# A change to a kernel

A Trainium2 kernel in Tile for eight cores. Each change is traced through the code before it is run; then its result is given, and at the end why.

## The inputs

From the reference program:

~~~python
kernel_name = 'mk_conv_seq_d2_conv_nchw96_r2_2b335a'
~~~

The reference program's inputs, by name, type and shape, before any split over the cores:

~~~text
x: bfloat16 [8, 48, 112, 112]
L0_conv_norm1_g: bfloat16 [48]
L0_conv_norm1_b: bfloat16 [48]
L0_conv_qkv_w: bfloat16 [48, 144]
L0_conv_qkv_b: bfloat16 [144]
L0_conv_proj_w: bfloat16 [48, 48]
L0_conv_proj_b: bfloat16 [48]
L0_conv_rel_bias_table: bfloat16 [169, 3]
L0_conv_norm2_g: bfloat16 [48]
L0_conv_norm2_b: bfloat16 [48]
L0_conv_fc1_w: bfloat16 [48, 192]
L0_conv_fc1_b: bfloat16 [192]
L0_conv_fc2_w: bfloat16 [192, 48]
L0_conv_fc2_b: bfloat16 [48]
L1_conv_dw_w: bfloat16 [48, 1, 7, 7]
L1_conv_dw_b: bfloat16 [48]
L1_conv_ln_g: bfloat16 [48]
L1_conv_ln_b: bfloat16 [48]
L1_conv_w1: bfloat16 [192, 48]
L1_conv_b1: bfloat16 [192]
L1_conv_grn_g: bfloat16 [192]
L1_conv_grn_b: bfloat16 [192]
L1_conv_w2: bfloat16 [48, 192]
L1_conv_b2: bfloat16 [48]
~~~

## The kernel

This version passes the check below.

~~~python
import numpy as np
import ml_dtypes
from contextlib import ExitStack
from concourse import mybir, bass
from concourse.ap import AP
from concourse.libnrt import PhysicalAddress, get_dma_mask_from_physical, logical_to_physical_core_id
BF = mybir.dt.bfloat16
F32 = mybir.dt.float32
ALU = mybir.AluOpType
ACTF = mybir.ActivationFunctionType
NB = ml_dtypes.bfloat16
HW = 12544
HALF = 6272
P = 112
def input_shard_spec():
    return {"x": (("core_a", "core_b", "hbm"), None, None, None)}
def _consts():
    c = {}
    c["ident"] = np.eye(128, dtype=NB)
    fl = np.zeros((128, 128), NB)
    for o in (0, 64):
        for m in range(49):
            fl[48 - m, o + m] = 1
    c["flip"] = fl
    cb = np.zeros((112, 112), np.float32)
    for o in (0, 64):
        cb[o:o + 48, o:o + 48] = np.eye(48) - 1.0 / 48
    c["cblk"] = cb
    du = np.zeros((48, 112), NB)
    du[:, 0:48] = np.eye(48)
    du[:, 64:112] = np.eye(48)
    c["dupI"] = du
    s48 = np.zeros((1, 112), NB)
    s48[0, 48] = 1
    c["sel48"] = s48
    mk = np.zeros((112, 2), np.float32)
    mk[0:49, 0] = 1
    mk[48, 1] = 1
    mk[64:112, 1] = 1
    c["mab"] = mk
    hi = np.zeros((112, 2), NB)
    hi[0:48, 0] = 1
    hi[64:112, 1] = 1
    c["halfind"] = hi
    hm = np.zeros((112, 3), np.float32)
    for o in (0, 64):
        for h in range(3):
            hm[o + 16 * h:o + 16 * h + 16, h] = 1
    c["hmask"] = hm
    om = np.zeros((128, 3, 128), NB)
    for r0 in (0, 64):
        for h in range(3):
            om[r0:r0 + 49, h, r0 + 16 * h:r0 + 16 * h + 16] = 1
        om[r0:r0 + 49, 0, r0 + 48:r0 + 64] = 1
    c["onesm"] = om
    big = np.zeros((42, 14, 120), NB)
    for ho in range(14):
        for cc in range(6):
            for dy in range(7):
                big[cc * 7 + dy, ho, cc * 20 + ho + dy] = 1
    c["big"] = big
    dm = np.zeros((42, 6), np.float32)
    for cc in range(6):
        dm[cc * 7:cc * 7 + 7, cc] = 1
    c["dmask"] = dm
    ds = np.zeros((128, 128), np.float32)
    for p in range(128):
        ds[p % 64, p] = 1
        ds[p % 64 + 64, p] = 1
    c["dupsel"] = ds
    c["ones"] = np.ones((128, 128), np.float32)
    packs = {}
    for name, keys, dt in (("pb", ("ident", "halfind", "dupI", "sel48", "flip", "onesm"), NB), ("pf", ("cblk", "hmask", "mab", "dmask", "dupsel", "ones"), np.float32)):
        w, offs = 0, {}
        for k in keys:
            offs[k] = (w, c[k].shape)
            w += int(np.prod(c[k].shape[1:]))
        t = np.zeros((128, w), dt)
        for k in keys:
            o, sh = offs[k]
            t[0:sh[0], o:o + int(np.prod(sh[1:]))] = c[k].reshape(sh[0], -1)
        packs[name] = (t, offs)
    packs["big"] = (c["big"].reshape(42, -1), None)
    z = np.zeros((48, HALF), NB)
    z[47] = 1
    packs["zeros"] = (z, None)
    return packs
    return c
def kernel(tc, ins, outs):
    nc = tc.nc
    ctx = ExitStack()
    with ctx:
        _body(tc, nc, ctx, ins, outs)
def _body(tc, nc, ctx, ins, outs):
    ctx.enter_context(nc.allow_non_contiguous_dma(reason="small parameter layouts"))
    ctx.enter_context(nc.allow_low_precision(reason="bf16 activations"))
    PK = _consts()
    C = {k: nc.inline_tensor(v[0], name="c_" + k) for k, v in PK.items()}
    main = ctx.enter_context(tc.tile_pool(name="main", bufs=1))
    xf = ins["x"][:, :, :, :].rearrange("b c h w -> (b c) (h w)")
    nc.scalar.preload_act_table_set("natural_log_exp_and_others")
    def mt(shape, dt, name):
        return main.tile(shape, dt, name=name)
    def col(ap):
        return ap.rearrange("(c o) -> c o", o=1)
    xs = mt([128, HALF], BF, "xs")
    cpb = mt([128, PK["pb"][0].shape[1]], BF, "cpb")
    nc.scalar.dma_start(out=cpb[:], in_=C["pb"][:, :])
    def xload(a, b):
        nc.sync.dma_start(out=xs[0:48, a * 112:b * 112], in_=xf[:, (3 + a) * 112:(3 + b) * 112])
        if b < 56:
            nc.sync.dma_start(out=xs[64:112, a * 112:b * 112], in_=xf[:, (59 + a) * 112:(59 + b) * 112])
        else:
            nc.sync.dma_start(out=xs[64:112, a * 112:53 * 112], in_=xf[:, (59 + a) * 112:112 * 112])
            nc.sync.dma_start(out=xs[64:112, 53 * 112:HALF], in_=xf[:, 0:336])
    xload(49, 56)
    cpf = mt([128, PK["pf"][0].shape[1]], F32, "cpf")
    def const(pk, t, key):
        o, sh = PK[pk][1][key]
        v = t[0:sh[0], o:o + int(np.prod(sh[1:]))]
        return v.rearrange("p (a b) -> p a b", a=sh[1]) if len(sh) == 3 else v
    halfind, ident, dupI, sel48, flip, onesm = (const("pb", cpb, k) for k in ("halfind", "ident", "dupI", "sel48", "flip", "onesm"))
    cblk, hmask, mab, dmask, dupsel, ones = (const("pf", cpf, k) for k in ("cblk", "hmask", "mab", "dmask", "dupsel", "ones"))
    V = mt([48, 16], BF, "V")
    nc.vector.memset(V[:], 0.0)
    vcol = {}
    def vload(src, name, eng=nc.scalar):
        i = len(vcol)
        vcol[name] = i
        eng.dma_start(out=V[:, i:i + 1], in_=col(src))
    def wload(src, n, name, eng=nc.scalar):
        t = mt([48, n], BF, name)
        eng.dma_start(out=t[:], in_=src)
        return t
    wraw = wload(ins["L0_conv_qkv_w"][:, :], 144, "wraw")
    nc.scalar.dma_start(out=cpf[:], in_=C["pf"][:, :])
    nc.scalar.dma_start(out=xs[48:49, :], in_=C["zeros"][47:48, :])
    nc.scalar.dma_start(out=xs[49:64, :], in_=C["zeros"][0:15, :])
    vload(ins["L0_conv_norm1_g"][:], "g1", nc.sync)
    vload(ins["L0_conv_norm1_b"][:], "b1", nc.sync)
    brow = mt([1, 3, 192], BF, "brow")
    nc.sync.dma_start(out=brow[:, 0, 0:144], in_=ins["L0_conv_qkv_b"][:].rearrange("(o n) -> o n", o=1))
    xload(0, 7)
    vload(ins["L0_conv_qkv_b"][96:144], "bv", nc.sync)
    vload(ins["L0_conv_proj_b"][:], "pb", nc.sync)
    wpr = wload(ins["L0_conv_proj_w"][:, :], 48, "wpr", nc.sync)
    for a in (7, 21, 35):
        xload(a, a + 14)
    biasT = mt([49, 147], BF, "biasT")
    tabT = nc.dram_tensor("tabT", [3, 169], BF)
    nc.gpsimd.dma_start(out=tabT[:, :], in_=ins["L0_conv_rel_bias_table"][:, :].rearrange("k h -> h k"))
    x1 = mt([128, HALF], BF, "x1")
    arena = mt([128, 24576], BF, "arena")
    xnw = arena[0:P, 0:6272].rearrange("p (w n) -> p w n", n=49)
    kb = [arena[0:P, 8192 + 2048 * i:10240 + 2048 * i].rearrange("p (w n) -> p w n", n=128) for i in range(2)]
    vb = [arena[:, 12288 + 6144 * i:18432 + 6144 * i].rearrange("p (w h n) -> p w h n", h=3, n=128) for i in range(2)]
    zt = mt([128, 1], BF, "zt")
    nc.vector.memset(zt[:], 0.0)
    nc.gpsimd.memset(arena[0:P, 8192:10240], 0.0)
    _bias_gather(nc, main, biasT, tabT)
    nc.gpsimd.memset(arena[0:P, 10240:12288], 0.0)
    nc.vector.memset(arena[:, 12288:18432], 0.0)
    nc.scalar.copy(arena[:, 18432:24576], AP(zt[:].tensor, zt[:].offset, [list(zt[:].ap[0]), [0, 6144]]))
    mhalf = mt([128, 14], F32, "mhalf")
    nc.gpsimd.memset(mhalf[:], -0.5)
    phalf = mt([128, 2], F32, "phalf")
    nc.gpsimd.memset(phalf[:], 0.5)
    late = ExitStack()
    mid = late.enter_context(tc.tile_pool(name="mid", bufs=1))
    work = late.enter_context(tc.tile_pool(name="work", bufs=2))
    PS = {}
    def ps1(tag="m"):
        return PS["a"].tile([128, 512], F32, name="ps_" + tag, tag=tag, bufs={"m": 4, "s": 2, "o": 2}[tag])
    def ps2():
        return ps1().rearrange("p (a b) -> p a b", a=1)
    PS["a"] = ctx.enter_context(tc.tile_pool(name="psa", bufs=1, space=bass.MemoryType.PSUM))
    def split2(ap):
        return ap.rearrange("p (a b) -> p a b", a=2)
    def vdup(names, tname):
        i, n = vcol[names[0]], len(names)
        pt = ps2()
        nc.tensor.matmul(pt[0:P, 0, 0:n], dupI, V[:, i:i + n], start=True, stop=True)
        t = mt([P, n], F32, tname)
        nc.vector.tensor_copy(t[:], pt[0:P, 0, 0:n])
        return {k: t[:, j:j + 1] for j, k in enumerate(names)}
    def vraw(name):
        return V[:, vcol[name]:vcol[name] + 1]
    def centered(w, g, n, name, b, k):
        bsel = mt([48, P], BF, name + "_bs")
        nc.vector.memset(bsel[:], 0.0)
        nc.vector.tensor_copy(bsel[:, 48:49], b)
        wg = mt([P, n], F32, name + "_wg")
        pd = ps2()
        nc.tensor.matmul(pd[0:P, 0, 0:n], dupI, w, start=True, stop=True)
        nc.vector.tensor_scalar(wg[:], pd[0:P, 0, 0:n], g, None, ALU.mult)
        pe = ps2()
        nc.tensor.matmul(pe[0:P, 0, 0:n], cblk, wg[:], start=True, stop=False)
        nc.tensor.matmul(pe[0:P, 0, 0:n], bsel[:], w, start=False, stop=False)
        nc.tensor.matmul(pe[0:P, 0, 0:n], sel48, brow[:, k, 0:n], start=False, stop=True)
        return pe
    def blk(name, m=128):
        t = mt([P, m], BF, name)
        nc.vector.memset(t[:], 0.0)
        return t
    def wbias(w_dup_ap, b, extra, name, mul=1.0):
        n = extra.shape[0]
        pt = ps2()
        m = w_dup_ap.shape[1]
        for o in range(0, 128, m):
            nc.tensor.matmul(pt[o:o + m, 0, 0:1], w_dup_ap, b, start=True, stop=True)
        o = mt([n, 1], F32, name)
        nc.vector.tensor_tensor(o[:], pt[0:n, 0, 0:1], extra, ALU.add)
        if mul != 1.0:
            nc.vector.tensor_scalar(o[:], o[:], mul, None, ALU.mult)
        return o
    VD = vdup(["g1", "b1", "bv", "pb"], "VD")
    pt = centered(wraw[:], VD["g1"], 144, "w1", vraw("b1"), 0)
    wq = blk("wq")
    wk = blk("wk")
    wv = blk("wv", 48)
    for o, k in ((0, 0), (64, 1)):
        s = slice(o, o + 48)
        nc.vector.tensor_scalar(wq[:, o:o + 48], pt[0:P, 0, 0:48], mab[:, k:k + 1], 0.25, ALU.mult, ALU.mult)
        nc.vector.tensor_copy(wk[s, o:o + 48], pt[s, 0, 48:96])
        nc.vector.tensor_copy(wv[s, :], pt[s, 0, 96:144])
    wp = blk("wp")
    pwp = ps2()
    nc.tensor.matmul(pwp[0:P, 0, 0:48], dupI, wpr[:], start=True, stop=True)
    for o in (0, 64):
        nc.vector.tensor_copy(wp[o:o + 48, o:o + 48], pwp[o:o + 48, 0, 0:48])
    ptv = ps2()
    nc.tensor.matmul(ptv[0:48, 0, 0:1], wraw[:, 96:144], vraw("b1"), start=True, stop=True)
    bv = mt([48, 1], BF, "bv")
    nc.vector.tensor_tensor(bv[:], ptv[0:48, 0, 0:1], VD["bv"][0:48, :], ALU.add)
    pb = wbias(wp[0:48, 0:64], bv[:], VD["pb"], "pb")
    expb = mt([128, 147], BF, "expb")
    def bias_prep():
        pbx = ps2()
        nc.tensor.matmul(pbx[:, 0, 0:147], flip[0:49, :], biasT[:], start=True, stop=True)
        nc.scalar.activation(expb[:], pbx[:, 0, 0:147], ACTF.Exp)
    counter = [0]
    def uid():
        counter[0] += 1
        return counter[0]
    def ln_sq(t, i):
        sqt = work.tile([P, 784], BF, name="sqt", bufs=3)
        nc.vector.tensor_tensor(sqt[:], t[0:P, 784 * i:784 * i + 784], t[0:P, 784 * i:784 * i + 784], ALU.mult)
        return sqt
    def ln_st(t, i, sqt):
        a = 784 * i
        pst = ps1()
        for j in range(7):
            m = 128 if j < 6 else 112
            nc.tensor.matmul(pst[0:m, 2 * j:2 * j + 2], t[0:P, a + 112 * j:a + 112 * j + m], halfind, start=True, stop=True)
            nc.tensor.matmul(pst[0:m, 14 + 2 * j:16 + 2 * j], sqt[:, 112 * j:112 * j + m], halfind, start=True, stop=True)
        return pst
    def ln_var(pst, eps):
        mm = work.tile([112, 14], F32, name="mm", bufs=4)
        nc.scalar.activation(mm[:], pst[0:112, 0:14], ACTF.Square, scale=1.0 / 48)
        var = work.tile([112, 14], F32, name="var", bufs=4)
        nc.vector.scalar_tensor_tensor(var[:], pst[0:112, 14:28], 1.0 / 48, mm[:], ALU.mult, ALU.subtract)
        nc.vector.tensor_scalar(var[:], var[:], 0.0, eps, ALU.max, ALU.add)
        return var
    def ln_rs(var, on_act):
        rs = mt([112, 14], BF, f"rs{uid()}")
        if on_act:
            nc.scalar.activation(var[:], var[:], ACTF.Ln)
            nc.scalar.activation(rs[:], var[:], ACTF.Exp, scale=-0.5)
        else:
            nc.gpsimd.tensor_tensor(rs[:], var[:], mhalf[0:112, :], ALU.pow)
        return rs
    rsbs = [mt([112, 14, 64], BF, f"rsb{k}") for k in range(3)]
    for r in rsbs:
        nc.gpsimd.memset(r[:], 0.0)
        nc.gpsimd.memset(r[:, 0:14:2, 48:49], 1.0)
    rcount = [0]
    def ln_x(rs):
        r = rsbs[rcount[0] % 3]
        rcount[0] += 1
        nc.gpsimd.tensor_copy(r[:, :, 0:48], rep(rs[:], 2, 48))
        return r
    def ln_rows(out, rsb, r0, nr):
        for j in range(nr):
            nc.tensor.matmul(out[:, 112 * j:112 * j + 112], rsb[:, 2 * (r0 + j):2 * (r0 + j) + 2, :].rearrange("p a b -> p (a b)"),
                             ident[0:112, 0:112], start=True, stop=True)
    wdw = mt([42, 8, 7], BF, "wdw")
    nc.sync.dma_start(out=wdw[:], in_=ins["L1_conv_dw_w"][:, :, :, :].rearrange("(g c) o y x -> (c o y) g x", c=6))
    bigc = mid.tile([42, 14, 120], BF, name="bigc")
    nc.sync.dma_start(out=bigc[:], in_=C["big"][:, :].rearrange("p (a b) -> p a b", a=14))
    wsel = mid.tile([42, 6, 8, 7], BF, name="wsel")
    dwbf = mt([84, 8], F32, "dwbf")
    def wsel_prep():
        for cc in range(6):
            nc.vector.tensor_scalar(wsel[:, cc, :, :], wdw[:], dmask[:, cc:cc + 1], None, ALU.mult)
        nc.vector.tensor_copy(dwbf[:], dwb[:])
    Tw = mid.tile([120, 56, 84], BF, name="Tw")
    def tw_prep(ho, eng):
        pt = ps1()
        nc.tensor.matmul(pt[0:120, 0:336], bigc[:, ho, :], wsel[:].rearrange("p c g x -> p (c g x)"), start=True, stop=True)
        dst = Tw[:].rearrange("p k (c o) -> p c k o", c=6)[:, :, :, ho]
        eng(dst, pt[0:120, 0:336].rearrange("p (c k) -> p c k", c=6))
    dwb = mt([84, 8], BF, "dwb")
    _load_dwb(nc, dwb, ins["L1_conv_dw_b"])
    def mlp_in(w, g, b, k, name):
        pt = centered(w, g, 192, name, b, k)
        wc = mt([P, 3, 128], BF, name + "_c")
        for T in range(2):
            nc.vector.tensor_scalar(wc[:, T, :], pt[0:P, 0, 0:128], mab[:, T:T + 1], None, ALU.mult)
            nc.vector.tensor_scalar(wc[:, 2, 64 * T:64 * T + 64], pt[0:P, 0, 128:192], mab[:, T:T + 1], None, ALU.mult)
        return wc
    def load_fb(src, name, eng=nc.sync):
        a = mt([128, 1], BF, name + "a")
        b = mt([128, 1], BF, name + "b")
        eng.dma_start(out=a[:], in_=col(src[0:128]))
        s2 = src[128:192]
        eng.dma_start(out=b[0:64, :], in_=col(s2))
        eng.dma_start(out=b[64:128, :], in_=col(s2))
        return a[:], b[:]
    w1r = wload(ins["L0_conv_fc1_w"][:, :], 192, "w1r", nc.sync)
    vload(ins["L0_conv_norm2_g"][:], "g2", nc.sync)
    vload(ins["L0_conv_norm2_b"][:], "b2", nc.sync)
    vload(ins["L0_conv_fc2_b"][:], "fb2", nc.sync)
    nc.sync.dma_start(out=brow[:, 1, :], in_=ins["L0_conv_fc1_b"][:].rearrange("(o n) -> o n", o=1))
    w2a = mt([128, 3, 128], BF, "w2a")
    nc.vector.memset(w2a[:], 0.0)
    nc.sync.dma_start(out=w2a[:, 0, 0:48], in_=ins["L0_conv_fc2_w"][0:128, :])
    nc.sync.dma_start(out=w2a[:, 1, 64:112], in_=ins["L0_conv_fc2_w"][0:128, :])
    nc.sync.dma_start(out=w2a[0:64, 2, 0:48], in_=ins["L0_conv_fc2_w"][128:192, :])
    nc.sync.dma_start(out=w2a[64:128, 2, 64:112], in_=ins["L0_conv_fc2_w"][128:192, :])
    L = {}
    def w_prep1():
        vd = vdup(["g2", "b2", "fb2"], "VD2")
        L[0] = mlp_in(w1r[:], vd["g2"], vraw("b2"), 1, "m0")
        L["fb2"] = vd["fb2"]
    w1n = mt([128, 2, 48], BF, "w1n")
    nc.sync.dma_start(out=w1n[:, 0, :], in_=ins["L1_conv_w1"][0:128, :])
    nc.sync.dma_start(out=w1n[0:64, 1, :], in_=ins["L1_conv_w1"][128:192, :])
    w1t = mt([48, 192], BF, "w1t")
    vload(ins["L1_conv_ln_g"][:], "lg", nc.sync)
    vload(ins["L1_conv_ln_b"][:], "lb", nc.sync)
    vload(ins["L1_conv_b2"][:], "cb2", nc.sync)
    nc.sync.dma_start(out=brow[:, 2, :], in_=ins["L1_conv_b1"][:].rearrange("(o n) -> o n", o=1))
    u01 = mt([128, 48], BF, "u01")
    u2 = mt([128, 48], BF, "u2")
    w2n = mt([48, 192], BF, "w2n")
    nc.sync.dma_start(out=w2n[:], in_=ins["L1_conv_w2"][:, :])
    gga, ggb = load_fb(ins["L1_conv_grn_g"], "gg", nc.sync)
    gba, gbb = load_fb(ins["L1_conv_grn_b"], "gb", nc.sync)
    def w_prep2():
        ptt = ps2()
        nc.tensor.matmul(ptt[0:48, 0, 0:128], w1n[:, 0, :], ident, start=True, stop=True)
        nc.tensor.matmul(ptt[0:48, 0, 128:192], w1n[0:64, 1, :], ident[0:64, 0:64], start=True, stop=True)
        nc.vector.tensor_copy(w1t[:], ptt[0:48, 0, 0:192])
        L["vd3"] = vdup(["lg", "lb", "cb2"], "VD3")
        L[1] = mlp_in(w1t[:], L["vd3"]["lg"], vraw("lb"), 2, "m1")
    v2a = mt([128, 3, 128], BF, "v2a")
    nc.vector.memset(v2a[:], 0.0)
    upad = mt([128, 2, 64], BF, "upad")
    nc.vector.memset(upad[:], 0.0)
    ob = mt([P, 1], F32, "ob")
    ggf = mt([128, 2], F32, "ggf")
    def w_prep3():
        ptu = ps2()
        nc.tensor.matmul(ptu[:, 0, 0:48], w2n[:, 0:128], ident[0:48, 0:48], start=True, stop=True)
        for o in (0, 64):
            nc.tensor.matmul(ptu[o:o + 64, 0, 48:96], w2n[:, 128:192], ident[0:48, 0:48], start=True, stop=True)
        nc.vector.tensor_copy(u01[:], ptu[:, 0, 0:48])
        nc.vector.tensor_copy(u2[:], ptu[:, 0, 48:96])
        nc.vector.tensor_copy(upad[:, 0, 0:48], u01[:])
        nc.vector.tensor_copy(upad[0:64, 1, 0:48], u2[0:64, :])
        pb2 = ps2()
        for o in (0, 64):
            nc.tensor.matmul(pb2[o:o + 64, 0, 0:1], upad[:, 0, :], gba, start=True, stop=False)
            nc.tensor.matmul(pb2[o:o + 64, 0, 0:1], upad[:, 1, :], gbb, start=False, stop=True)
        nc.vector.tensor_tensor(ob[:], pb2[0:P, 0, 0:1], L["vd3"]["cb2"], ALU.add)
        nc.vector.tensor_copy(ggf[:, 0:1], gga)
        nc.vector.tensor_copy(ggf[:, 1:2], ggb)
    st = [dict() for _ in range(8)]
    ORD = (7, 0, 1, 2, 3, 4, 5, 6)
    def a_sq(p):
        st[p]["sq"] = ln_sq(xs, ORD[p])
    def a_st(p):
        st[p]["pst"] = ln_st(xs, ORD[p], st[p]["sq"])
    def a_var(p):
        st[p]["var"] = ln_var(st[p]["pst"], 1e-5)
    def a_rs(p):
        st[p]["rsb"] = ln_x(ln_rs(st[p]["var"], True))
    def a_apply(p):
        i = ORD[p]
        w0 = 16 * i
        for ra, nr in ((0, 4), (4, 3)):
            bc = ps1()
            ln_rows(bc, st[p]["rsb"], ra, nr)
            xin = xs[0:P, (7 * i + ra) * 112:(7 * i + ra + nr) * 112].rearrange("p (r w) -> p r w", r=nr)
            bin_ = bc[0:P, 0:nr * 112].rearrange("p (r w) -> p r w", r=nr)
            dst = xnw[:, w0:w0 + 16, 7 * ra:7 * ra + 7 * nr].rearrange("p j (r c) -> p r j c", c=7)
            nc.vector.tensor_tensor(dst[:, :, 0:15, :], xin[:, :, 3:108].rearrange("p r (j c) -> p r j c", c=7),
                                    bin_[:, :, 3:108].rearrange("p r (j c) -> p r j c", c=7), ALU.mult)
            nc.vector.tensor_tensor(dst[:, :, 15, 0:4], xin[:, :, 108:112], bin_[:, :, 108:112], ALU.mult)
            nc.vector.tensor_tensor(dst[:, :, 15, 4:7], xin[:, :, 0:3], bin_[:, :, 0:3], ALU.mult)
    def a_q(p):
        i = ORD[p]
        w0 = 16 * i
        q = st[p]["q"] = work.tile([P, 784], BF, name="q")
        for s in range(2):
            pq = ps1()
            nc.tensor.matmul(pq[:, 0:392], wq[:], xnw[:, w0 + 8 * s:w0 + 8 * s + 8, :], start=True, stop=True)
            st[p]["pq", s] = pq
    def a_qe(p):
        for s in range(2):
            nc.scalar.copy(st[p]["q"][:, 392 * s:392 * s + 392], st[p]["pq", s][0:P, 0:392])
    def a_qm(p):
        qm = st[p]["qm"] = work.tile([P, 3, 784], BF, name="qm")
        for h in range(3):
            nc.vector.tensor_scalar(qm[:, h, :], st[p]["q"][:], hmask[:, h:h + 1], None, ALU.mult)
    def a_k(p):
        w0 = 16 * ORD[p]
        for s in range(2):
            pk = st[p]["pk", s] = ps1()
            nc.tensor.matmul(pk[:, 0:392], wk[:], xnw[:, w0 + 8 * s:w0 + 8 * s + 8, :], start=True, stop=True)
    def a_ke(p):
        for s in range(2):
            for o in (0, 64):
                nc.vector.tensor_copy(kb[p % 2][o:o + 48, 8 * s:8 * s + 8, o:o + 49],
                                      st[p]["pk", s][o:o + 48, 0:392].rearrange("p (j n) -> p j n", n=49))
    def a_v(p, s):
        i = ORD[p]
        pv = st[p]["pv", s] = [ps1(), ps1()]
        for j in range(8):
            for k, o in ((0, 0), (1, 64)):
                nc.tensor.matmul(pv[k][o:o + 49, 48 * j:48 * j + 48], xnw[o:o + 48, 16 * i + 8 * s + j, :], wv[o:o + 48, :], start=True, stop=True)
    def a_ve(p, s):
        pv = st[p]["pv", s]
        for k, o in ((0, 0), (1, 64)):
            srcp = pv[k][o:o + 49, 0:384].rearrange("p (j h d) -> p j h d", h=3, d=16)
            nc.scalar.copy(_diag(vb[p % 2], o, 49, 8 * s, 8, o), srcp)
    SG = ((0, 3), (3, 3), (6, 3), (9, 3), (12, 2), (14, 2))
    def a_s(p, g):
        i = ORD[p]
        if g == 0:
            st[p]["PR"] = work.tile([128, 16, 147], BF, name="PR")
            st[p]["PT"] = work.tile([128, 16, 147], BF, name="PT")
        PR, PT, qm = st[p]["PR"], st[p]["PT"], st[p]["qm"]
        for w0, n in SG[2 * g:2 * g + 2]:
            pss = ps1("s")
            for j in range(n):
                w = w0 + j
                nc.tensor.matmul(pss[:, 147 * j:147 * j + 147], kb[p % 2][:, w, :], qm[:, :, 49 * w:49 * w + 49], start=True, stop=True)
            nc.scalar.activation(PR[:, w0:w0 + n, :], pss[:, 0:147 * n], ACTF.Exp)
        w0, n = SG[2 * g][0], 2 * SG[2 * g][1]
        nc.gpsimd.tensor_tensor(PT[:, w0:w0 + n, :], PR[:, w0:w0 + n, :], rep(expb[:], 1, n), ALU.mult)
    def a_pv(p, s):
        i = ORD[p]
        PT = st[p]["PT"]
        po = st[p]["po", s] = ps1("o")
        for j in range(8):
            w = 8 * s + j
            for h in range(3):
                nc.tensor.matmul(po[:, 49 * j:49 * j + 49], vb[p % 2][:, w, h, :], PT[:, w, 49 * h:49 * h + 49], start=(h == 0), stop=(h == 2))
    def a_sum(p, s):
        i = ORD[p]
        PT = st[p]["PT"]
        if s == 0:
            st[p]["at"] = work.tile([P, 784], BF, name="at")
        psm = ps1()
        for h in range(3):
            nc.tensor.matmul(psm[:, 0:392], onesm[:, h, :], PT[:, 8 * s:8 * s + 8, 49 * h:49 * h + 49], start=(h == 0), stop=(h == 2))
        st[p]["psm", s] = psm
    def a_rcp(p, s):
        psm = st[p]["psm", s]
        lnv = work.tile([P, 392], F32, name="lnv")
        nc.scalar.activation(lnv[:], psm[0:P, 0:392], ACTF.Ln)
        rcp = st[p]["rcp", s] = work.tile([P, 392], BF, name="rcp")
        st[p]["exp"] = nc.scalar.activation(rcp[:], lnv[:], ACTF.Exp, scale=-1.0)
    def a_at(p, s):
        nc.vector.tensor_tensor(st[p]["at"][:, 392 * s:392 * s + 392], st[p]["po", s][0:P, 0:392], st[p]["rcp", s][:], ALU.mult)
    def a_proj(p):
        i = ORD[p]
        at4 = st[p]["at"][:].rearrange("p (j r c) -> p r j c", r=7, c=7)
        r0 = 7 * i
        for ra, rb in ((0, 4), (4, 7)):
            nr = rb - ra
            pp = ps1()
            pv3 = pp[:, 0:112 * nr].rearrange("p (r w) -> p r w", r=nr)
            nc.tensor.matmul(pv3[:, :, 3:108], wp[:], at4[:, ra:rb, 0:15, :], start=True, stop=True)
            nc.tensor.matmul(pv3[:, :, 108:112], wp[:], at4[:, ra:rb, 15, 0:4], start=True, stop=True)
            nc.tensor.matmul(pv3[:, :, 0:3], wp[:], at4[:, ra:rb, 15, 4:7], start=True, stop=True)
            cs = slice((r0 + ra) * 112, (r0 + rb) * 112)
            nc.vector.scalar_tensor_tensor(x1[0:P, cs], pp[0:P, 0:112 * nr], pb[:], xs[0:P, cs], ALU.add, ALU.add)
    def a_sq2(p):
        st[p]["sq2"] = ln_sq(x1, ORD[p])
    def a_st2(p):
        st[p]["pst2"] = ln_st(x1, ORD[p], st[p]["sq2"])
    def a_var2(p):
        st[p]["var2"] = ln_var(st[p]["pst2"], 1e-5)
    def a_rs2(p):
        m1[ORD[p]]["rs"] = ln_rs(st[p]["var2"], p < 6)
    m1 = [dict() for _ in range(8)]
    def run(f, p, *a):
        if 0 <= p < 8:
            f(p, *a)
    E = mybir.EngineType
    CE = {E.PE, E.Activation, E.DVE, E.Pool}
    with ExitStack():
        a_sq(0)
        a_st(0)
        a_var(0)
        a_rs(0)
        a_sq(1)
        a_st(1)
        a_apply(0)
        a_var(1)
        a_rs(1)
        a_sq(2)
        a_q(0)
        a_k(0)
        a_qe(0)
        a_qm(0)
        a_ke(0)
        a_st(2)
        a_apply(1)
        a_var(2)
        a_rs(2)
        a_sq(3)
        a_v(0, 0)
        wsel_prep()
        bias_prep()
        for t in range(0, 11):
            run(a_at, t - 2, 1)
            run(a_s, t, 0)
            run(a_proj, t - 2)
            run(a_pv, t - 1, 0)
            run(a_sum, t - 1, 0)
            run(a_q, t + 1)
            run(a_rcp, t - 1, 0)
            run(a_qe, t + 1)
            run(a_s, t, 1)
            run(a_qm, t + 1)
            run(a_st, t + 3)
            if t:
                run(a_v, t, 0)
            run(a_var, t + 3)
            run(a_ve, t, 0)
            run(a_rs, t + 3)
            run(a_pv, t - 1, 1)
            run(a_k, t + 1)
            run(a_ke, t + 1)
            run(a_at, t - 1, 0)
            run(a_s, t, 2)
            run(a_sum, t - 1, 1)
            run(a_rcp, t - 1, 1)
            run(a_st2, t - 3)
            run(a_var2, t - 3)
            run(a_v, t, 1)
            run(a_ve, t, 1)
            run(a_rs2, t - 3)
            run(a_apply, t + 2)
            run(a_sq, t + 4)
            run(a_sq2, t - 2)
            if t in (2, 3, 4):
                (w_prep1, w_prep2, w_prep3)[t - 2]()
            for ho in range(2 * t, min(2 * t + 2, 14)):
                tw_prep(ho, nc.scalar.copy if ho % 2 else nc.vector.tensor_copy)
    def ln_b(xn, t, i, rs):
        a = 784 * i
        for s, r0, nr in ((0, 0, 4), (1, 4, 3)):
            bc = ps1()
            ln_rows(bc, rs, r0, nr)
            n = 112 * nr
            nc.vector.tensor_tensor(xn[:, 448 * s:448 * s + n], t[0:P, a + 448 * s:a + 448 * s + n], bc[0:P, 0:n], ALU.mult)
    def fc1(xn, wc, T, s, write):
        ph = ps1("so"[(T + s) % 2])
        nc.tensor.matmul(ph[:, 0:392], wc[:, T, :], xn[:, 392 * s:392 * s + 392], start=True, stop=True)
        write(T, s, ph)
    def fc2(h, s, ws):
        pf = ps1()
        for T in range(3):
            nc.tensor.matmul(pf[:, 0:392], ws[:, T, :], h(T, s), start=(T == 0), stop=(T == 2))
        return pf
    xd = nc.dram_tensor("xd", [8, 48, 20, 112], BF)
    yd = nc.dram_tensor("yd", [8, 48, 14, 112], BF)
    z3 = AP(C["zeros"][:, :].tensor, 0, [[336, 48], [112, 3], [1, 112]])
    nc.sync.dma_start(out=xd[0, :, 0:3, :], in_=z3)
    nc.sync.dma_start(out=xd[7, :, 17:20, :], in_=z3)
    cin = mid.tile([120, 8, 8, 118], BF, name="cin")
    nc.gpsimd.memset(cin[:, :, :, 0:3], 0.0)
    nc.gpsimd.memset(cin[:, :, :, 115:118], 0.0)
    def xpieces(b):
        if b == 0:
            return ((3, 64, 53, 3), (6, 0, 0, 14))
        if b < 4:
            return ((0, 0, 14 * b - 6, 20),)
        if b == 4:
            return ((0, 0, 50, 6), (6, 64, 0, 14))
        if b < 7:
            return ((0, 64, 14 * (b - 4) - 6, 20),)
        return ((0, 64, 36, 17),)
    def m1_x(i):
        m1[i]["rsb"] = ln_x(m1[i]["rs"])
    def m1_b(i):
        m1[i]["xn"] = work.tile([P, 784], BF, name="xn", bufs=3)
        ln_b(m1[i]["xn"], x1, i, m1[i]["rsb"])
    def m1_w(i):
        def wr(T, s, ph):
            if s == 0:
                m1[i][T] = work.tile([128, 2, 392], BF, name=f"h{T}")
            nc.scalar.activation(m1[i][T][:, s, :], ph[:, 0:392], ACTF.Gelu)
        return wr
    def m1_f(i, T, s):
        fc1(m1[i]["xn"], L[0], T, s, m1_w(i))
    def m1_o(i):
        for s in range(2):
            pf = fc2(lambda T, s: m1[i][T][:, s, :], s, w2a)
            xx = x1[0:P, 784 * i + 392 * s:784 * i + 392 * s + 392]
            nc.vector.scalar_tensor_tensor(xx, pf[0:P, 0:392], L["fb2"], xx, ALU.add, ALU.add)
    y = xs
    def conv_in(st):
        for b in (st, st + 4):
            for r, p0, rr, n in xpieces(b):
                nc.sync.dma_start(out=xd[b, :, r:r + n, :].rearrange("c r w -> c (r w)"), in_=x1[p0:p0 + 48, rr * 112:(rr + n) * 112])
        for b in (st, st + 4):
            nc.sync.dma_start(out=cin[:, b, :, 3:115], in_=xd[b].rearrange("(g c) r w -> (c r) g w", g=8))
    ycs = {}
    def conv_mm(st, gq):
        if gq == 0:
            ycs[st] = work.tile([84, 2, 8, 112], BF, name="yc")
        yc = ycs[st]
        pc = ps1()
        for gg in range(2):
            g = 2 * gq + gg
            for dx in range(7):
                nc.tensor.matmul(pc[0:84, 224 * gg:224 * gg + 224], Tw[:, g * 7 + dx, :], cin[:, st:st + 5:4, g, dx:dx + 112], start=(dx == 0), stop=(dx == 6))
        for gg in range(2):
            g = 2 * gq + gg
            nc.vector.tensor_scalar(yc[:, :, g, :], pc[0:84, 224 * gg:224 * gg + 224].rearrange("p (b w) -> p b w", b=2), dwbf[:, g:g + 1], None, ALU.add)
    def conv_out(st):
        yc = ycs[st]
        for k, b in enumerate((st, st + 4)):
            nc.sync.dma_start(out=yd[b].rearrange("(g c) r w -> (c r) g w", g=8), in_=yc[:, k, :, :])
        for b in (st, st + 4):
            if b == 0:
                pcs = ((0, 3, 64, 53), (3, 14, 0, 0))
            elif b < 4:
                pcs = ((0, 14, 0, 14 * b - 3),)
            elif b == 4:
                pcs = ((0, 3, 0, 53), (3, 14, 64, 0))
            else:
                pcs = ((0, 14, 64, 14 * (b - 4) - 3),)
            for a, e, p0, rr in pcs:
                nc.sync.dma_start(out=y[p0:p0 + 48, rr * 112:(rr + e - a) * 112], in_=yd[b, :, a:e, :].rearrange("c r w -> c (r w)"))
    Y = arena[:, 0:18816].rearrange("p (t b n) -> p t b n", t=3, n=784)
    acc = mt([128, 3, 8], F32, "acc")
    m2 = [dict() for _ in range(8)]
    def m2_ln(i):
        m2[i]["rs"] = ln_rs(ln_var(ln_st(y, i, ln_sq(y, i)), 1e-6), False)
    def m2_x(i):
        m2[i]["rsb"] = ln_x(m2[i]["rs"])
    def m2_b(i):
        m2[i]["xn"] = work.tile([P, 784], BF, name="xn", bufs=3)
        ln_b(m2[i]["xn"], y, i, m2[i]["rsb"])
    def m2_w(i):
        def wr(T, s, ph):
            yt = Y[:, T, i, :]
            nc.scalar.activation(yt[:, 392 * s:392 * s + 392], ph[:, 0:392], ACTF.Gelu)
        return wr
    def m2_s(i, T):
        yt = Y[:, T, i, :]
        junk = work.tile([128, 784], BF, name="junk")
        if T == 2:
            nc.scalar.activation(junk[:], yt, ACTF.Square, accum_out=acc[:, T, i:i + 1])
        else:
            nc.vector.tensor_tensor_reduce(out=junk[:], in0=yt, in1=yt, scale=1.0, scalar=0.0, op0=ALU.mult, op1=ALU.add, accum_out=acc[:, T, i:i + 1])
    def m2_f(i, T, s):
        fc1(m2[i]["xn"], L[1], T, s, m2_w(i))
    def m2_F(i, between=()):
        for T in range(3):
            m2_f(i, T, 0)
            m2_f(i, T, 1)
            if T < len(between):
                between[T]()
        for T in range(3):
            m2_s(i, T)
    with tc.manual_schedule(engines={E.SP}):
        B = list(ORD)
        m1_x(B[0])
        m1_x(B[1])
        m1_b(B[0])
        for t in range(9):
            if t < 8:
                with tc.issue_after(st[7]["exp"].ins) if t == 0 else ExitStack():
                    m1_f(B[t], 0, 0)
                m1_f(B[t], 0, 1)
                if t + 2 < 8:
                    m1_x(B[t + 2])
                m1_f(B[t], 1, 0)
                m1_f(B[t], 1, 1)
                if t + 1 < 8:
                    m1_b(B[t + 1])
                m1_f(B[t], 2, 0)
                m1_f(B[t], 2, 1)
            if t:
                m1_o(B[t - 1])
            if t in (4, 5, 7, 8):
                conv_in({4: 0, 5: 1, 7: 2, 8: 3}[t])
            for q in {6: (0,), 7: (1, 2), 8: (3,)}.get(t, ()):
                conv_mm(0, q)
        conv_out(0)
        for q in range(4):
            conv_mm(1, q)
        conv_out(1)
        conv_mm(2, 0)
        m2_ln(0)
        conv_mm(2, 1)
        conv_mm(2, 2)
        m2_x(0)
        conv_mm(2, 3)
        conv_out(2)
        m2_b(0)
        conv_mm(3, 0)
        m2_ln(1)
        m2_f(0, 0, 0)
        m2_f(0, 0, 1)
        conv_mm(3, 1)
        m2_ln(2)
        m2_f(0, 1, 0)
        m2_f(0, 1, 1)
        m2_s(0, 0)
        m2_x(1)
        conv_mm(3, 2)
        m2_f(0, 2, 0)
        m2_f(0, 2, 1)
        m2_b(1)
        conv_mm(3, 3)
        conv_out(3)
        m2_x(2)
        m2_s(0, 1)
        m2_s(0, 2)
        m2_ln(3)
        m2_F(1, (lambda: m2_b(2), lambda: m2_x(3)))
        m2_ln(4)
        m2_F(2, (lambda: m2_b(3), lambda: m2_x(4)))
        m2_ln(5)
        m2_F(3, (lambda: m2_b(4), lambda: m2_x(5)))
        m2_ln(6)
        m2_F(4, (lambda: m2_b(5), lambda: m2_x(6)))
        m2_ln(7)
        m2_F(5, (lambda: m2_b(6), lambda: m2_x(7)))
        m2_F(6, (lambda: m2_b(7),))
        m2_F(7)
    ss = mt([128, 3], F32, "ss")
    nc.vector.tensor_reduce(ss[:], acc[:], mybir.AxisListType.X, ALU.add)
    gx = mt([128, 2], F32, "gx")
    nc.vector.tensor_tensor(gx[:, 0:1], ss[:, 0:1], ss[:, 1:2], ALU.add)
    pg = ps2()
    nc.tensor.matmul(pg[:, 0, 0:1], dupsel, ss[:, 2:3], start=True, stop=True)
    nc.vector.tensor_copy(gx[:, 1:2], pg[:, 0, 0:1])
    nc.gpsimd.tensor_tensor(gx[:], gx[:], phalf[:], ALU.pow)
    gs = mt([128, 1], F32, "gs")
    nc.vector.tensor_scalar(gs[:], gx[:, 1:2], 0.5, None, ALU.mult)
    nc.vector.tensor_tensor(gs[:], gs[:], gx[:, 0:1], ALU.add)
    nc.tensor.matmul(pg[:, 0, 8:9], ones, gs[:], start=True, stop=True)
    rm = mt([128, 1], F32, "rm")
    nc.vector.tensor_scalar(rm[:], pg[:, 0, 8:9], 1.0 / 192, 1e-6, ALU.mult, ALU.add)
    nc.vector.reciprocal(rm[:], rm[:])
    nx = mt([128, 2], F32, "nx")
    nc.vector.tensor_scalar(nx[:], gx[:], rm[:], None, ALU.mult)
    nc.vector.tensor_tensor(nx[:], nx[:], ggf[:], ALU.mult)
    nc.vector.tensor_scalar(nx[:], nx[:], 1.0, None, ALU.add)
    nc.vector.tensor_scalar(v2a[:, 0, 0:48], u01[:], nx[:, 0:1], None, ALU.mult)
    nc.vector.tensor_scalar(v2a[:, 1, 64:112], u01[:], nx[:, 0:1], None, ALU.mult)
    nc.vector.tensor_scalar(v2a[0:64, 2, 0:48], u2[0:64, :], nx[0:64, 1:2], None, ALU.mult)
    nc.vector.tensor_scalar(v2a[64:128, 2, 64:112], u2[64:128, :], nx[64:128, 1:2], None, ALU.mult)
    res = xs
    for i in range(8):
        for s in range(2):
            pf = fc2(lambda T, s: Y[:, T, i, 392 * s:392 * s + 392], s, v2a)
            cs = slice(784 * i + 392 * s, 784 * i + 392 * s + 392)
            nc.vector.scalar_tensor_tensor(res[0:P, cs], pf[0:P, 0:392], ob[:], x1[0:P, cs], ALU.add, ALU.add)
    late.close()
    rpool = ctx.enter_context(tc.tile_pool(name="rpool", bufs=1, reuse_waits="tile"))
    recv = rpool.tile([112, 7, HALF], BF, name="recv")
    of = outs[0][:, :, :, :].rearrange("b c h w -> b c (h w)")
    PIECES = (((0, 0, 14, 3), (64, 0, 14, 59)), ((0, 14, 14, 17), (64, 14, 14, 73)),
              ((0, 28, 14, 31), (64, 28, 14, 87)), ((0, 42, 14, 45), (64, 42, 11, 101), (64, 53, 3, 0)))
    nbits = 0
    for r in range(1, 8):
        m = get_dma_mask_from_physical(logical_to_physical_core_id(r, 0, trn_type="TRN2"), logical_to_physical_core_id(0, 0, trn_type="TRN2"))
        nbits += bin(m).count("1")
    with tc.collective(replica_groups=[list(range(8))], shared_outs=[recv[:]], sems=4) as cc:
        for arm in tc.SwitchCoreId([E.Pool, E.SP, E.Activation], n=128):
            rank = arm.logical % 8
            if rank == 0:
                for pcs in PIECES:
                    for e, (p0, rr, n, o) in enumerate(pcs):
                        (nc.sync if e % 2 else nc.scalar).dma_start(out=of[0, :, o * 112:(o + n) * 112], in_=res[p0:p0 + 48, rr * 112:(rr + n) * 112])
                cc.wait_entry_barrier(synchronizes=[recv[:]])
                for k, pcs in enumerate(PIECES):
                    cc.wait_inc(cc.sems[k], nbits * len(pcs), acquire=[recv[p0:p0 + 48, :, rr * 112:(rr + n) * 112] for p0, rr, n, o in pcs])
                    for e, (p0, rr, n, o) in enumerate(pcs):
                        (nc.sync if e % 2 else nc.scalar).dma_start(out=of[1:8, :, o * 112:(o + n) * 112].rearrange("r c n -> c r n"), in_=recv[p0:p0 + 48, :, rr * 112:(rr + n) * 112])
                continue
            ps_ = int(arm) % 128
            pd = logical_to_physical_core_id(arm.logical - rank, arm.node_id_4, trn_type="TRN2")
            mask = get_dma_mask_from_physical(ps_, pd)
            pa = PhysicalAddress.from_phys(pd)
            for k, pcs in enumerate(PIECES):
                for p0, rr, n, o in pcs:
                    cc.remote_dma(recv[p0:p0 + 48, rank - 1, rr * 112:(rr + n) * 112], res[p0:p0 + 48, rr * 112:(rr + n) * 112], remote_sem=cc.sems[k], pid=pa.pnc, routing_id=pa.rid, dma_engine_mask=mask)
def rep(ap, axis, n):
    dims = [list(d) for d in ap.ap]
    dims.insert(axis, [0, n])
    return AP(ap.tensor, ap.offset, dims)
def _diag(t, p0, np_, w0, npairs, o):
    b = t[p0:p0 + np_, w0:w0 + npairs, 0, o:o + 16]
    return AP(b.tensor, b.offset, [list(b.ap[0]), [384, npairs], [144, 3], [1, 16]])
def _bias_gather(nc, main, biasT, tabT):
    t1 = main.tile([7, 39, 7], BF, name="bt1")
    base = tabT[:, :]
    nc.sync.dma_start(out=t1[:], in_=AP(base.tensor, 0, [[1, 7], [13, 39], [1, 7]]))
    t1v = t1[:].rearrange("p (h a) x -> p h (a x)", h=3)
    for my in range(7):
        nc.sync.dma_start(out=biasT[7 * my:7 * my + 7, :].rearrange("p (h n) -> p h n", h=3), in_=t1v[:, :, 7 * my:7 * my + 49])
def _load_dwb(nc, dwb, src):
    base = src[:]
    for cc in range(6):
        nc.sync.dma_start(out=dwb[14 * cc:14 * cc + 14, :], in_=AP(base.tensor, cc, [[0, 14], [6, 8]]))
~~~

## The check

Each version is built for the chip and then run in the instruction-level simulator with its race detector on. The run must end, and the outputs must be finite and agree with the reference within bounds. A version can fail by a data race, a semaphore race, a deadlock, NaN or inf, wrong values, a read of memory that it has not written, or a refusal by the build. The simulator fills memory that was never written with NaN and refuses most reads of bytes that still belong to an earlier tile. Tile gives a tile its slot at its first write; tiles of one tag take their slots in the order in which the code first writes them, while other ready work may be reordered; a deadlock over slots is found when the kernel is built. The race detector takes semaphore waits and drains, with what follows from them, as order. Queue order serves between TensorE's matmuls and transposes, except in the row-tile case below; on another engine it does not order a compute instruction's write after an earlier compute instruction's read, whatever the distance. It also counts as data races, when nothing orders them, two engines on one PSUM bank and 32-partition quadrant, reads included; two matmuls from different row tiles of one tiling mode into one bank and quadrant; and two Pool instructions in which different Q7 cores both read or both write the same 16 partitions, the cores being counted from each operand's start partition. A wait on an engine's compute instruction covers its earlier compute instructions. Most reads of SBUF or PSUM bytes last written under another tensor's name are refused, padding included.

## Change 1, to the kernel above

~~~diff
--- before.py
+++ after.py
@@ -11,6 +11,9 @@
 NB = ml_dtypes.bfloat16
 HW = 12544
 HALF = 6272
+BITS1 = 16256.0
+SUM_BITS = 1.0
+BIAS_BITS = 3693.0
 P = 112
 def input_shard_spec():
     return {"x": (("core_a", "core_b", "hbm"), None, None, None)}
@@ -470,10 +473,10 @@
         psm = st[p]["psm", s]
         lnv = work.tile([P, 392], F32, name="lnv")
         nc.scalar.activation(lnv[:], psm[0:P, 0:392], ACTF.Ln)
-        rcp = st[p]["rcp", s] = work.tile([P, 392], BF, name="rcp")
-        st[p]["exp"] = nc.scalar.activation(rcp[:], lnv[:], ACTF.Exp, scale=-1.0)
+        rcp = st[p]["rcp", s] = arena[0:P, 784 * ORD[p] + 392 * s:784 * ORD[p] + 392 * s + 392]
+        st[p]["exp"] = nc.scalar.activation(rcp, lnv[:], ACTF.Exp, scale=-1.0)
     def a_at(p, s):
-        nc.vector.tensor_tensor(st[p]["at"][:, 392 * s:392 * s + 392], st[p]["po", s][0:P, 0:392], st[p]["rcp", s][:], ALU.mult)
+        nc.vector.tensor_tensor(st[p]["at"][:, 392 * s:392 * s + 392], st[p]["po", s][0:P, 0:392], st[p]["rcp", s], ALU.mult)
     def a_proj(p):
         i = ORD[p]
         at4 = st[p]["at"][:].rearrange("p (j r c) -> p r j c", r=7, c=7)
@@ -561,6 +564,108 @@
                 (w_prep1, w_prep2, w_prep3)[t - 2]()
             for ho in range(2 * t, min(2 * t + 2, 14)):
                 tw_prep(ho, nc.scalar.copy if ho % 2 else nc.vector.tensor_copy)
+    I16 = mybir.dt.int16
+    dev = mt([P, 2, 784], I16, "dev")
+    nc.gpsimd.memset(dev[:], int(BITS1))
+    def chk(i):
+        v = arena[0:P, 784 * i:784 * i + 784].bitcast(I16)
+        for k, op in enumerate((ALU.max, ALU.min)):
+            nc.gpsimd.tensor_tensor(dev[:, k, :], v, dev[:, k, :], op)
+    flag = mt([1, 1], mybir.dt.int32, "flag")
+    def chk_flag():
+        mx = mt([128, 2], F32, "chkm")
+        ext = mt([P, 2], F32, "chkx")
+        eb = mt([128, 147], F32, "chke")
+        nc.vector.memset(mx[:], 0.0)
+        nc.vector.tensor_reduce(ext[:, 0:1], dev[:, 0, :], mybir.AxisListType.X, ALU.max)
+        nc.vector.tensor_reduce(ext[:, 1:2], dev[:, 1, :], mybir.AxisListType.X, ALU.min)
+        nc.gpsimd.tensor_scalar(ext[:], ext[:], BITS1, 0.0, ALU.subtract, ALU.abs_max)
+        nc.vector.tensor_tensor(mx[0:P, 0:1], ext[:, 0:1], ext[:, 1:2], ALU.max)
+        nc.gpsimd.tensor_scalar(eb[:], expb[:].bitcast(I16), BITS1, 0.0, ALU.subtract, ALU.abs_max)
+        nc.vector.tensor_reduce(mx[:, 1:2], eb[:], mybir.AxisListType.X, ALU.max)
+        nc.vector.tensor_scalar(mx[:, 0:1], mx[:, 0:1], SUM_BITS, None, ALU.is_gt)
+        nc.vector.tensor_scalar(mx[:, 1:2], mx[:, 1:2], BIAS_BITS, None, ALU.is_gt)
+        nc.vector.tensor_tensor(mx[:, 0:1], mx[:, 0:1], mx[:, 1:2], ALU.add)
+        pf = ps1()
+        nc.tensor.matmul(pf[0:1, 0:1], mx[:, 0:1], ones[:, 0:1], start=True, stop=True)
+        nc.vector.tensor_copy(flag[:], pf[0:1, 0:1])
+    def a_s_max(p, biasQ):
+        PT = st[p]["PT"] = work.tile([128, 16, 147], BF, name="PT")
+        for w in range(16):
+            pss = ps1("s")
+            for h in range(3):
+                nc.tensor.matmul(pss[0:49, 128 * h:128 * h + 128], st[p]["qm"][:, h, 49 * w:49 * w + 49], kb[p % 2][:, w, :], start=True, stop=True)
+            sc = work.tile([49, 6, 64], F32, name="sc", bufs=1)
+            nc.vector.tensor_tensor(sc[:], pss[0:49, 0:384].rearrange("p (a b) -> p a b", a=6), biasQ[:], ALU.add)
+            mx = work.tile([49, 12], F32, name="scm", bufs=1)
+            nc.vector.tensor_reduce(mx[:, 0:6], sc[:, :, 0:49], mybir.AxisListType.X, ALU.max)
+            nc.vector.tensor_tensor(sc[:, :, 0:49], sc[:, :, 0:49], rep(mx[:, 0:6], 2, 49), ALU.subtract)
+            nc.scalar.activation(sc[:, :, 0:49], sc[:, :, 0:49], ACTF.Exp)
+            nc.vector.tensor_reduce(mx[:, 6:12], sc[:, :, 0:49], mybir.AxisListType.X, ALU.add)
+            nc.vector.reciprocal(mx[:, 6:12], mx[:, 6:12])
+            pn = work.tile([49, 6, 64], BF, name="pn", bufs=1)
+            nc.vector.memset(pn[:], 0.0)
+            nc.vector.tensor_tensor(pn[:, :, 0:49], sc[:, :, 0:49], rep(mx[:, 6:12], 2, 49), ALU.mult)
+            ptr = ps1("o")
+            for h in range(3):
+                nc.tensor.matmul(ptr[:, 49 * h:49 * h + 49], pn[:, 2 * h:2 * h + 2, :].rearrange("p a b -> p (a b)"), ident[0:49, 0:49], start=True, stop=True)
+            nc.vector.tensor_copy(PT[:, w, :], ptr[:, 0:147])
+    def fallback():
+        xload(0, 28)
+        xload(28, 56)
+        nc.gpsimd.memset(arena[0:P, 8192:12288], 0.0)
+        nc.vector.memset(arena[:, 12288:24576], 0.0)
+        bk = work.tile([128, 147], BF, name="bk", bufs=1)
+        pbx = ps1()
+        nc.tensor.matmul(pbx[:, 0:147], flip[0:49, :], biasT[:], start=True, stop=True)
+        nc.vector.tensor_copy(bk[:], pbx[:, 0:147])
+        biasQ = work.tile([49, 6, 64], F32, name="biasQ", bufs=1)
+        pbq = ps1()
+        for h in range(3):
+            nc.tensor.matmul(pbq[0:49, 128 * h:128 * h + 128], bk[:, 49 * h:49 * h + 49], ident, start=True, stop=True)
+        nc.vector.tensor_copy(biasQ[:], pbq[0:49, 0:384].rearrange("p (a b) -> p a b", a=6))
+        for p in range(8):
+            a_sq(p)
+            a_st(p)
+            a_var(p)
+            a_rs(p)
+            a_apply(p)
+            a_q(p)
+            a_qe(p)
+            a_qm(p)
+            a_k(p)
+            a_ke(p)
+            for s in range(2):
+                a_v(p, s)
+                a_ve(p, s)
+            a_s_max(p, biasQ)
+            for s in range(2):
+                a_pv(p, s)
+                a_sum(p, s)
+                a_rcp(p, s)
+                a_at(p, s)
+            a_proj(p)
+            a_sq2(p)
+            a_st2(p)
+            a_var2(p)
+            a_rs2(p)
+        for i in range(8):
+            m1_x(i)
+            m1_b(i)
+            for T in range(3):
+                for s in range(2):
+                    m1_f(i, T, s)
+            m1_o(i)
+        for k in range(4):
+            conv_in(k)
+            for q in range(4):
+                conv_mm(k, q)
+            conv_out(k)
+        for i in range(8):
+            m2_ln(i)
+            m2_x(i)
+            m2_b(i)
+            m2_F(i)
     def ln_b(xn, t, i, rs):
         a = 784 * i
         for s, r0, nr in ((0, 0, 4), (1, 4, 3)):
@@ -692,6 +797,7 @@
                 m1_f(B[t], 0, 1)
                 if t + 2 < 8:
                     m1_x(B[t + 2])
+                chk(B[t])
                 m1_f(B[t], 1, 0)
                 m1_f(B[t], 1, 1)
                 if t + 1 < 8:
@@ -705,6 +811,7 @@
             for q in {6: (0,), 7: (1, 2), 8: (3,)}.get(t, ()):
                 conv_mm(0, q)
         conv_out(0)
+        chk_flag()
         for q in range(4):
             conv_mm(1, q)
         conv_out(1)
@@ -747,6 +854,9 @@
         m2_F(5, (lambda: m2_b(6), lambda: m2_x(7)))
         m2_F(6, (lambda: m2_b(7),))
         m2_F(7)
+    unsafe = nc.values_load(flag[:], min_val=0, max_val=256)
+    with tc.If(unsafe > 0):
+        fallback()
     ss = mt([128, 3], F32, "ss")
     nc.vector.tensor_reduce(ss[:], acc[:], mybir.AxisListType.X, ALU.add)
     gx = mt([128, 2], F32, "gx")
~~~

### Trace

1. The diff, hunk by hunk.
 - Constants: `BITS1`, `SUM_BITS = 1.0`, `BIAS_BITS`.
 - `a_rcp`/`a_at`: the `rcp` work tile (bf16, two slots) becomes a slice of `arena` at columns `784*ORD[p]+392*s`.
 - - New `dev`, `chk`, `flag`, `chk_flag`, `a_s_max`, `fallback`: new main tiles, work tags `sc`, `scm`, `pn`, `bk`, `biasQ`, and further use of the PSUM tags "m", "s", "o".
 - `chk(B[t])` joins the mlp loop, and `chk_flag()` follows `conv_out(0)`.
 - After `m2_F(7)`: `values_load` of `flag`, then `tc.If(unsafe > 0): fallback()`.

2. The rcp slice. `xnw` is `arena[0:P, 0:6272]` with 16 windows of 49, so block i is columns 784i to 784i+783, and rcp of p lands exactly on p's own xnw block. Is xnw still needed? Its readers are `a_q(p)`, traced at t=p-1 (p=0 before the loop), then `a_k(p)` likewise and `a_v(p,0)`, `a_v(p,1)` at t=p (`a_v(0,0)` before the loop). `a_rcp(p,0)` comes at t=p+1. For p=0, ORD 7: columns 5488–6271, written at t=1 after `a_v(0,1)` of t=0. For p=7, ORD 6: columns 4704–5487, written at t=8. `a_apply` writes each block once, before its readers. The access is through one tile, so Tile orders ACT behind the TensorE reads. This closes.

3. `chk`. It reads block `B[t]` as int16 on Pool and folds it into `dev[:,0]` and `dev[:,1]`, both set to 16256 (0x3F80, bf16 1.0). All blocks have been written by t=8 of the attention loop, before the first trip here. The overwriter is `Y[:, 0, i]`, the same columns, in `m2_f`, traced later in the same tile. All Pool operands start at partition 0, so a partition stays with one Q7 core. Everything is in SBUF, which Pool may access.

4. `chk_flag`. `mx` is zeroed on 128 rows, then rows 0–111 of column 0 are written, and column 1 is written in full. `ext` gets both columns. The count matmul contracts 128 values of 0, 1 or 2, at most 256, equal to `max_val=256`. `flag` is int32 in SBUF, written by a DVE copy from PSUM. `pf` takes an "m" slot after `conv_mm(0, 3)` and is freed by that copy; its inputs depend only on attention results, so no slot cycle appears.

5. Which way does the branch go? A softmax sum over 49 keys near 49 gives rcp near 0.0204, bits about 15527, some 730 from 16256. This exceeds `SUM_BITS` 1.0 on practically every input, so `fallback` should run and supply the whole result. It has to be right in full.

6. State restored by `fallback`. `xs` was overwritten as `y`, but `conv_out` writes only rows 0–47 and 64–111; rows 48–63, with the ones row at 48, survive. `xload(0,28)` fills rows 0–27 of both halves. `xload(28,56)` takes the else arm: 25 image rows from 87 to 111, then 3 from image row 0. That matches the first load. Columns 8192–12287 (`kb`) and 12288–24575 (`vb`) had been partly overwritten by `Y` (0–18815) and are zeroed again, since `a_ke` and `_diag` write only blocks. `xnw` is rewritten by each `a_apply`. The `rsbs` ones columns stay, because `ln_x` writes only 0:48.

7. `a_s_max` by hand. For window w and head h, lhsT is `qm[:, h, 49w:49w+49]` (112×49) and rhs `kb[:, w, :]` (112×128), giving 49 queries by keys A at 0–48 and B at 64–112. Three heads fill 384 fp32 columns, 1536 bytes of one 2 KiB bank. Viewed as six groups of 64, these are (head, half). `bk` is keys by (head, query); multiplying it as lhsT by `ident` gives 49×128 per head, the same layout. The max, subtraction, Exp, sum, reciprocal and multiply use columns 0–48; `pn` is zeroed first, so 49–63 are zero. lhsT `pn[:, 2h:2h+2, :]` (49×128) with a 49×49 identity gives keys by queries at `49*h`, which is `PT[:, w, :]`. The values match the `a_s` order.

8. Does unit-sum PT break the later steps? `a_sum` yields about 1, Ln then Exp about 1, and `a_at` multiplies by it: harmless. `vb` and `onesm` are zero on key rows 49–63 and 113–127. The omitted k bias adds a per-query constant in both paths, which softmax cancels.

9. PSUM in the branch. Could slots lock? Per p, `a_q` takes two "m" tiles and `a_qe` frees them; `a_k` two, `a_ke` frees; `a_v` two, `a_ve` frees; "m" has four. "s" is one per window, freed by the DVE add; "o" is one per window, freed by the copy into PT, and then `po`. Every consumer follows its producer. The three matmuls into `pss` or `ptr` share one row position and write disjoint columns; each has `start=True` and nothing accumulates across them. As the Trainium skill's PSUM page puts it, `first_mm` clears bits and not data, so earlier heads survive.

10. Rest of the branch. `m1[ORD[p]]["rs"]` is refreshed by `a_rs2`, and `a_proj` rewrites all of `x1[0:P]` before `m1_o` adds in place. Convolution starts only when all eight m1 blocks are done, so neighbour rows are ready. The `xd` zero rows and `cin` side columns are never overwritten. `Tw`, `dwbf` and the `L` weights stay in unique slots. Does `acc` accumulate twice? It is never cleared before the first pass, whose accumulator outputs would otherwise add to NaN fill; so they overwrite, and the second pass replaces them.

11. Space. Main is about 95 KB before the change, mid 28.5 KB, and work about 67 KB without rcp. The additions are `dev` 3136, scratch about 4.2 KB in work, and 24 small `rs` tiles plus check tiles under 2 KB. The total is near 200 KB against the about 208 KiB of the SBUF page, more than 5 KiB clear. After `late.close()`, `recv` at 87,808 bytes takes the freed range.

12. Operand legality. The two SBUF inputs of every new DVE instruction start at partition 0, so the quadrant hazard of the Trainium skill's VectorE page does not arise. PSUM writes come only from TensorE, and each DVE instruction has at most one PSUM input. The bitcast views keep the tile's two-byte width and name.

13. Weighing. No fault was found. The riskiest new access is the reuse of `arena` as rcp, xnw, kb and vb after `Y` has filled it; the two memsets at the head of `fallback`, together with `a_apply` rewriting each xnw block, close it. The remaining doubt is the builder's handling of a large `If` with slot-sharing tiles. The forecast is a pass.

Verdict before the run: it passes the check (chance of passing: 75 in 100).

### Result

The version was refused by the build.

~~~text
AssertionError: tensor_scalar on nc.gpsimd: op0=subtract and op1=abs_max must each be one of bypass, add, subtract, mult, max, min, is_equal, is_gt, is_ge, is_le, is_lt, the Pool engine's TENSOR_SCALAR op set (neuron-cc: NCC_IXCG966 "Instruction engine check failed (Pool)"; a bit-vector op pair is a Vector-engine-only form there, NCC_IBIR766). not_equal and the bit-vector ops run on nc.vector.tensor_scalar; divide, pow, mod and abs_max on neither engine's tensor_scalar
~~~

## Trying a fix

The build refuses a `tensor_scalar` on `nc.gpsimd` with `op0=subtract` and `op1=abs_max`: Pool's list has `subtract` but not `abs_max`, and the message adds that `abs_max` is on neither engine's `tensor_scalar`. Change 1 brings in two such lines in `chk_flag`, one on `ext`, one making `eb` from the bits of `expb`. Moving them to Vector would therefore fail too. A repair has to form the distance from `BITS1` with allowed operations. `dev` starts at 16256 and is folded by max and min, so `ext[:, 0:1]` is never below `BITS1` and `ext[:, 1:2]` never above it: one subtraction in each direction gives both distances. `eb` has either sign, so its distance is the larger of its maximum and the maximum of its negation. Both lines need mending.

~~~diff
--- before.py
+++ after.py
@@ -580,8 +580,13 @@
         nc.vector.tensor_reduce(ext[:, 0:1], dev[:, 0, :], mybir.AxisListType.X, ALU.max)
         nc.vector.tensor_reduce(ext[:, 1:2], dev[:, 1, :], mybir.AxisListType.X, ALU.min)
-        nc.gpsimd.tensor_scalar(ext[:], ext[:], BITS1, 0.0, ALU.subtract, ALU.abs_max)
+        nc.vector.tensor_scalar(ext[:, 0:1], ext[:, 0:1], BITS1, None, ALU.subtract)
+        nc.vector.tensor_scalar(ext[:, 1:2], ext[:, 1:2], -1.0, BITS1, ALU.mult, ALU.add)
         nc.vector.tensor_tensor(mx[0:P, 0:1], ext[:, 0:1], ext[:, 1:2], ALU.max)
-        nc.gpsimd.tensor_scalar(eb[:], expb[:].bitcast(I16), BITS1, 0.0, ALU.subtract, ALU.abs_max)
-        nc.vector.tensor_reduce(mx[:, 1:2], eb[:], mybir.AxisListType.X, ALU.max)
+        bx = mt([128, 2], F32, "chkb")
+        nc.vector.tensor_scalar(eb[:], expb[:].bitcast(I16), BITS1, None, ALU.subtract)
+        nc.vector.tensor_reduce(bx[:, 0:1], eb[:], mybir.AxisListType.X, ALU.max)
+        nc.vector.tensor_scalar(eb[:], eb[:], -1.0, None, ALU.mult)
+        nc.vector.tensor_reduce(bx[:, 1:2], eb[:], mybir.AxisListType.X, ALU.max)
+        nc.vector.tensor_tensor(mx[:, 1:2], bx[:, 0:1], bx[:, 1:2], ALU.max)
         nc.vector.tensor_scalar(mx[:, 0:1], mx[:, 0:1], SUM_BITS, None, ALU.is_gt)
         nc.vector.tensor_scalar(mx[:, 1:2], mx[:, 1:2], BIAS_BITS, None, ALU.is_gt)
~~~

Only `subtract`, `mult`, `add` and `max` remain in the two distances, and 16-bit integers are exact in fp32, so both thresholds see the intended values. The new tile `chkb` adds 8 bytes per partition before padding, small against the margin of more than 5 KiB. The refusal came while `chk_flag` was being traced, so `values_load`, the large `tc.If` and everything in `fallback` are still untried; a second fault there is the main risk. Chance of passing: 62 in 100.

The patched version was refused by the build.

~~~text
(TensorTensor: I-2289)Source Kernel "test_kernel:timed_kernel"File "kernel.py",line 573 [ERROR] [NCC_EBIR039] Integer operation max with dtype int16 not supported on Pool engine - This operation/dtype combination is not supported on Pool engine. Bitwise ops (and, or, xor, not) are only supported on DVE for 32-bit integers. abs_value_int is a unary op and not valid for TensorTensor.
~~~

### A second try, on top of the first

The first fault is gone: nothing about `abs_max` is reported, and a second refusal that it hid now shows. The message names a TensorTensor, instruction I-2289 at line 573 of `kernel.py`: integer `max` with dtype int16 is not supported on the Pool engine. In `chk`, change 1 views a block of `arena` as `I16` and runs `nc.gpsimd.tensor_tensor` on it and `dev`, first with `ALU.max`, then with `ALU.min`. The max is the operation named; the min, in the same loop, likely meets the same check. It is the only printed integer elementwise call left on Pool, since the first try put the `expb` line on Vector. A repair has to fold the same bits elsewhere. Vector computes in fp32, exact for integers below 2^24, so the int16 values survive, even where their bf16 reading would be NaN or negative.

~~~diff
--- before.py
+++ after.py
@@ -571,5 +571,5 @@
         v = arena[0:P, 784 * i:784 * i + 784].bitcast(I16)
         for k, op in enumerate((ALU.max, ALU.min)):
-            nc.gpsimd.tensor_tensor(dev[:, k, :], v, dev[:, k, :], op)
+            nc.vector.tensor_tensor(dev[:, k, :], v, dev[:, k, :], op)
     flag = mt([1, 1], mybir.dt.int32, "flag")
     def chk_flag():
~~~

Both folds now run on Vector, with both SBUF inputs starting at partition 0 and the output written over its own input element by element. No tile or byte is added, and Tile orders the Pool memset of `dev` before them and the later `Y` writes after them. The build now goes further, so later checks on `values_load`, the large `tc.If` and the untried `fallback` may still refuse or fail; these keep the chance moderate. Chance of passing: 64 in 100.

The patched version passed the check.

The run confirms that the build accepts the new distances and the Vector folds and that the outputs pass, though the patched version was not run on a chip. The patch cures both faults and keeps `chk`, the flag and `fallback`. It moves these steps from Pool to Vector. No run tested the `ext` and `eb` hunks apart, nor the min alone. The int16 memset of `dev` stays on Pool, and needs no mending.

## Why change 1 failed

Two rules decide the case, both known from the build's refusals. Each op of a Pool `tensor_scalar` has to be in a short list, and dropping Pool alone does not rescue an op that Vector's form lacks as well. Pool's `tensor_tensor` is limited by the pair of operation and dtype, so an op that passes the first rule can still be refused on 16-bit integers.

The unmodified kernel kept clear of both. It had no `tensor_scalar` on Pool, and its Pool `tensor_tensor` calls were `ALU.pow` and `ALU.mult` on floating-point tiles.

On a chip. The build refuses this version, so no program exists and nothing reaches a chip.

The trace in hindsight. Step 4 missed the first fault. It walked `chk_flag` through its rows, its count and its PSUM slot, but never asked whether the engine takes the two ops. Step 3 checked `chk` on Pool for memory and core split, and passed over the operation and the int16 view together. Step 12, headed operand legality, looked at Vector quadrants, PSUM access and the bitcast's width and name, so it missed both refusals.

The engines, the ops and the dtype are all printed in the diff. That the kernel before the change used neither form marked them as untested.

Step 13's "No fault was found" therefore does not hold. Its remaining doubt, the large `If`, did not decide this case: the patched version keeps that block and passed.

Step 5's arithmetic stands: 1/49 in bf16 has bits 15527, which is 729 below 16256. That the branch is taken is inferred from it; the result shows no branch.

To carry over. When a change adds elementwise work on `nc.gpsimd`, check each ALU op against the set that the Pool engine accepts for that kind of instruction, and check it together with the dtype: `pow` passes in a Pool tensor_tensor here, yet it is not in the tensor_scalar list. `abs_max` is outside that set for tensor_scalar, and by the message outside the Vector engine's tensor_scalar too; an int16 max in a Pool tensor_tensor is refused, and the same fold is accepted on Vector.
